# A change to a kernel

A Trainium2 kernel in raw Bass. Each change is traced through the code before it is run; then its result is given, and at the end why.

## The inputs

The reference program's inputs, by name, type and shape:

~~~text
x: float32 [1250, 1024]
src: int32 [21250]
dst: int32 [21250]
edge_type_8: int32 [21250]
L0_gnn_weight: float32 [8, 1024, 1024]
L0_gnn_root: float32 [1024, 1024]
L0_gnn_bias: float32 [1024]
L0_gnn_w_gate: float32 [2048, 1024]
L0_gnn_b_gate: float32 [1024]
L0_ffn_gate_w: float32 [8, 1024]
L0_ffn_w1: float32 [8, 1024, 256]
L0_ffn_w2: float32 [8, 256, 1024]
L0_ffn_w3: float32 [8, 1024, 256]
~~~

## The kernel

This version passes the check below. Parts that the changes do not touch are left out, as marked.

~~~python
import numpy as np
import concourse.bass as bass
from concourse import mybir
from contextlib import ExitStack
F32 = mybir.dt.float32
F32R = mybir.dt.float32r
BF16 = mybir.dt.bfloat16
I32 = mybir.dt.int32
U32 = mybir.dt.uint32
ALU = mybir.AluOpType
ACT = mybir.ActivationFunctionType
AX = mybir.AxisListType
P = 128
BANK = 512
# ... lines 15 to 35 left out
def build_program(nc, x, src, dst, edge_type, weight, root, bias, w_gate, b_gate,
                  gate_w, w1, w2, w3, out):
    s = shapes(x, src, weight, w1, gate_w)
    N, D, R, X, H, NT, NP, KC, HC = (s[k] for k in ("N", "D", "R", "X", "H", "NT", "NP", "KC", "HC"))
    E, EFULL, EREST, ECOLS, ET, MT, MTE = (
# ... lines 41 to 46 left out
    with ExitStack() as ctx:
        psum = [ctx.enter_context(nc.psum_tensor(f"bank{i}", [P, BANK], F32)) for i in range(8)]
        def sem(name):
            return ctx.enter_context(nc.semaphore(name))
# ... lines 51 to 54 left out
            def put(self, name, shape, dt):
                n = size[dt] * int(np.prod(shape[1:]))
                n = -(-n // 32) * 32
                assert self.at + n <= self.end, (name, self.at + n - self.end)
                t = nc.alloc_sbuf_tensor_at(name, shape, dt, offset=self.at)
                self.at += n
                return t
        KB = 1024
# ... lines 63 to 71 left out
        ident = keep.put("ident", [P, P], F32)
# ... lines 73 to 89 left out
        XN2 = dram("XN2", (NP, D))
# ... lines 91 to 113 left out
        before = z2t.put("before", [P, NT, ECOLS], F32)
# ... lines 115 to 165 left out
        YB, PLACE_BANK, COUNT_BANK = 4, psum[6], psum[7]
# ... lines 167 to 172 left out
        w_hi, w_lo = sem("w_hi_written"), sem("w_lo_written")
# ... lines 174 to 182 left out
        with nc.Block() as block:
            @block.sync
            def _(sp):
                def load(r, h, q, first=False):
                    n = r * 8 + h * 4 + q
                    if not first:
                        sp.wait_ge(w_lo, n - 1)
# ... lines 190 to 232 left out
            def _(act):
                def split_hi(r, h, q, first=False):
# ... lines 235 to 239 left out
                    nc.scalar.activation(whi[h][:, 2 * q:2 * q + 2, :], place, ACT.Copy).then_inc(w_hi, 1)
                def evacuate(r, h, j, first=False):
                    m = r * 2 * NT + h * NT + j
                    slot = (h * NT + j) % YB
                    act.wait_ge(y_ready, m + 1)
                    if not (first and h * NT + j < YB):
                        act.wait_ge(y_out[slot], 16 * (r * (2 * NT // YB) + (h * NT + j) // YB))
                    nc.scalar.activation(yout[:, slot], psum[slot][:], ACT.Copy).then_inc(y_evac, 1)
# ... lines 248 to 251 left out
                def x_hi(j):
                    for n in (2 * j, 2 * j + 1):
                        g = n % 2
                        act.wait_ge(tr_done, n + 1)
                        nc.scalar.activation(xhi[:, 4 * g:4 * g + 4, j * P:(j + 1) * P],
                                             psum[4 + n % 4][:].rearrange("p (k n) -> p k n", k=4),
                                             ACT.Copy).then_inc(hi_done, 1)
# ... lines 259 to 285 left out
            def _(dve):
                v = nc.vector
                def split_lo(r, h, q):
                    dve.wait_ge(w_hi, r * 8 + h * 4 + q + 1)
                    v.tensor_tensor(wlo[h][:, 2 * q:2 * q + 2, :], staged(r, h, q)[0],
                                    whi[h][:, 2 * q:2 * q + 2, :].bitcast(F32), ALU.subtract).then_inc(w_lo, 1)
# ... lines 292 to 365 left out
                def normalize(g):
# ... lines 367 to 381 left out
                    for j in range(a, b):
                        v.tensor_scalar(x_tile(j), x_tile(j), mean[:, j:j + 1], rstd[:, j:j + 1],
                                        ALU.subtract, ALU.mult).then_inc(norm_ready, 1)
                def x_lo(*tiles):
                    for n in (n for j in tiles for n in (2 * j, 2 * j + 1)):
# ... lines 387 to 389 left out
                        v.tensor_tensor(xlo[at], psum[4 + n % 4][:].rearrange("p (k n) -> p k n", k=4),
                                        xhi[at].bitcast(F32), ALU.subtract).then_inc(lo_done, 1)
# ... lines 392 to 443 left out
            def _(pool):
                built = sem("built")
                nc.gpsimd.memset(ident[:], 0.0).then_inc(built, 1)
# ... lines 447 to 467 left out
                for t in range(ET):
                    nc.gpsimd.indirect_dma_start(
                        out=edge_w[:, t:t + 1], out_offset=None, in_=INV,
                        in_offset=bass.IndirectOffsetOnAxis(ap=edge_key[:, t:t + 1], axis=0)).then_inc(w_gathered, 16)
                for j in range(NT):
                    pool.dma_start(acc[:, j * D:(j + 1) * D], bias.partition_broadcast(P)).then_inc(acc_set, 16)
# ... lines 474 to 476 left out
            def _(pe):
                def product(r, h, j, first=False):
                    m = r * 2 * NT + h * NT + j
                    slot = (h * NT + j) % YB
# ... lines 481 to 485 left out
                    for k in range(KC):
                        if j == 0 and k % 2 == 0:
                            pe.wait_ge(w_lo, r * 8 + h * 4 + k // 2 + 1)
# ... lines 489 to 543 left out
        GR, HR, SR = 5, 3, 4
# ... lines 545 to 550 left out
        w_hi, w_lo, w_free = sem("w3_hi_written"), sem("w3_lo_written"), sem("w3_half_used")
# ... lines 552 to 571 left out
        with nc.Block() as block:
            @block.sync
            def _(sp):
                def load(g, q):
                    n = 4 * (g - 1) + q
                    if n >= 2:
                        sp.wait_ge(w_lo, n - 1)
                    w = root if g < 2 else w_gate[D:2 * D, :]
                    sp.dma_start(stage[:, q % 2], w_rows(w, q, g % 2)).then_inc(w_in[q % 2], 16)
                for g in range(4):
                    for j in range(NT):
# ... lines 583 to 585 left out
                        if j == 2 and g == 3:
                            sp.wait_ge(w_lo, 12)
# ... lines 588 to 601 left out
            def _(pool):
                for t in range(ET + 1):
                    if t < ET:
                        if t >= GR:
                            pool.wait_ge(g_used, t - GR + 1)
                        nc.gpsimd.indirect_dma_start(
                            out=gath[:, t % GR], out_offset=None, in_=Y,
                            in_offset=bass.IndirectOffsetOnAxis(ap=edge_row[:, t:t + 1], axis=0)).then_inc(g_in[t % GR], 16)
# ... lines 610 to 615 left out
            def _(act):
                def split_hi(g, q):
# ... lines 618 to 622 left out
                    nc.scalar.activation(whi[0][:, 2 * q:2 * q + 2, :], stage[:, q % 2], ACT.Copy).then_inc(w_hi, 1)
                def edges_hi(t):
# ... lines 625 to 627 left out
                    nc.scalar.activation(ghi[:, t % HR], gath[:, t % GR], ACT.Copy,
                                         scale=edge_w[:, t:t + 1]).then_inc(g_hi, 1)
                def evacuate(g, j):
                    act.wait_ge(y_ready, g * NT + j + 1)
                    if g * NT + j >= 2:
                        act.wait_ge(y_out[j % 2], 16 * (g * (NT // 2) + j // 2))
                    nc.scalar.activation(yout[:, j % 2], psum[j % 2][:], ACT.Copy).then_inc(y_evac, 1)
# ... lines 635 to 642 left out
            def _(dve):
                v = nc.vector
                def split_lo(g, q):
                    dve.wait_ge(w_hi, 4 * (g - 1) + q + 1)
                    v.tensor_tensor(wlo[0][:, 2 * q:2 * q + 2, :], stage[:, q % 2],
                                    whi[0][:, 2 * q:2 * q + 2, :].bitcast(F32), ALU.subtract).then_inc(w_lo, 1)
                def edges_lo(t):
                    dve.wait_ge(g_hi, t + 1)
                    v.scalar_tensor_tensor(glo[:, t % GR], gath[:, t % GR], edge_w[:, t:t + 1],
                                           ghi[:, t % HR].bitcast(F32), ALU.mult, ALU.subtract).then_inc(g_lo, 1)
# ... lines 653 to 672 left out
            def _(pe):
                def product(g, j, k):
                    if k == 0 and g * NT + j >= 2:
                        pe.wait_ge(y_evac, g * NT + j - 1)
                    if g and j == 0 and k % 2 == 0:
                        pe.wait_ge(w_lo, 4 * (g - 1) + k // 2 + 1)
# ... lines 679 to 686 left out
                def edges(t):
# ... lines 688 to 693 left out
                    for c in range(2):
                        bank = psum[2 + 2 * (n % 3) + c]
                        cols = slice(c * BANK, (c + 1) * BANK)
# ... lines 697 to 736 left out
        w_hi, w_lo = sem("wg_hi_written"), sem("wg_lo_written")
# ... lines 738 to 746 left out
        with nc.Block() as block:
            @block.sync
            def _(sp):
# ... lines 750 to 759 left out
                def load(n):
                    if n >= 6:
                        sp.wait_ge(w_lo, n - 5)
# ... lines 763 to 767 left out
                sp.dma_start(gw_rows[0:X, :], gate_w).then_inc(small_in, 16)
# ... lines 769 to 776 left out
                for j in range(NT + 1):
# ... lines 778 to 789 left out
                    sp.dma_start(XN2[d * P:(d + 1) * P, :], xn2[:, d % 2]).then_inc(xn2_out[d % 2], 16)
# ... lines 791 to 794 left out
            def _(pool):
                pool.wait_ge(rows_in, 16)
                for j in range(NT):
# ... lines 798 to 800 left out
                    nc.gpsimd.tensor_tensor(th[:, i], th[:, i], xn[:, i], ALU.subtract).then_inc(diff_done, 1)
# ... lines 802 to 805 left out
            def _(act):
                def split_hi(n):
# ... lines 808 to 810 left out
                    nc.scalar.activation(wghi[:, 2 * q:2 * q + 2, h * HALF:(h + 1) * HALF], place,
                                         ACT.Copy).then_inc(w_hi, 1)
                def u_part(j):
                    for g in range(2):
# ... lines 815 to 817 left out
                        nc.scalar.activation(uhi[:, j % 2, g * BANK:(g + 1) * BANK], psum[g][:],
                                             ACT.Copy).then_inc(uhi_done, 1)
# ... lines 820 to 822 left out
                    nc.scalar.activation(th[:, j % 2], u[:, j % 2], ACT.Tanh).then_inc(th_done, 1)
                def xt_part(j):
                    for g in range(2):
# ... lines 826 to 828 left out
                        nc.scalar.activation(xn2t[:, 4 * g:4 * g + 4, :],
                                             psum[g][:].rearrange("p (k n) -> p k n", k=4),
                                             ACT.Copy).then_inc(tx_evac, 1)
# ... lines 832 to 837 left out
                nc.scalar.activation(gw_t[:], psum[7][:, 0:KC * X].rearrange("p (k e) -> p k e", e=X),
                                     ACT.Copy).then_inc(gwt_evac, 1)
# ... lines 840 to 847 left out
            def _(dve):
                v = nc.vector
                step = chain(dve)
                def split_lo(n):
                    h, q = n // 4, n % 4
                    dve.wait_ge(w_hi, n + 1)
                    at = (slice(None), slice(2 * q, 2 * q + 2), slice(h * HALF, (h + 1) * HALF))
                    v.tensor_tensor(wglo[at], wg_staged(n)[0], wghi[at].bitcast(F32), ALU.subtract).then_inc(w_lo, 1)
# ... lines 856 to 858 left out
                def u_low(j):
                    for g in range(2):
                        dve.wait_ge(uhi_done, 2 * j + g + 1)
                        at = (slice(None), j % 2, slice(g * BANK, (g + 1) * BANK))
                        v.tensor_tensor(ulo[at], psum[g][:], uhi[at].bitcast(F32), ALU.subtract).then_inc(ulo_done, 1)
                def x_norm(j):
                    i = j % 2
                    dve.wait_ge(x_in[i], 16 * (j // 2 + 1))
                    v.tensor_scalar(xn[:, i], xr[:, i], mean[:, j:j + 1], rstd[:, j:j + 1],
                                    ALU.subtract, ALU.mult).then_inc(xn_done, 1)
                def finish(j):
# ... lines 870 to 898 left out
                    v.tensor_scalar(xn2[:, i], x1[:, i], ag2[:, 0:1], rs[:, 3:4],
                                    ALU.subtract, ALU.mult).then_inc(xn2_done, 1)
# ... lines 901 to 920 left out
            def _(pe):
# ... lines 922 to 933 left out
                def turn_x(j, free):
                    turn(j, xn2, xn2_done, free, tx_done)
                def gate(j, c):
# ... lines 937 to 940 left out
                    for k in range(KC):
                        if j == 0 and k % 2 == 0:
                            pe.wait_ge(w_lo, 4 * c + k // 2 + 1)
                        at, cols = slice(k * P, (k + 1) * P), slice(c * BANK, (c + 1) * BANK)
# ... lines 945 to 949 left out
                def logits(j):
                    pe.wait_ge(tx_evac, 2 * (j + 1))
                    pe.wait_ge(gwt_evac, 1)
                    for k in range(KC):
                        ins = pe.matmul(LOGITS[:, j * X:(j + 1) * X], xn2t[:, k], gw_t[:, k],
                                        start=(k == 0), stop=(k == KC - 1))
# ... lines 956 to 958 left out
                for k in range(KC):
                    ins = pe.transpose(psum[7][:, k * X:(k + 1) * X], gw_rows[0:X, k * P:(k + 1) * P], ident[0:X, 0:X])
                ins.then_inc(gwt_done, 1)
                for j in range(NT):
# ... lines 963 to 965 left out
                    if j >= 2:
                        turn_x(j - 2, lambda g: [(ulo_done, 2 * min(j + 1, NT - 1) + g + 1)])
# ... lines 968 to 970 left out
                for j in (NT - 2, NT - 1):
                    turn_x(j, lambda g: [(tx_evac, 2 * (j - 1) + g + 1)])
                    logits(j)
        z5 = Zone(OFF_T, LIMIT - OFF_T)
        C2 = 2 * NT
        lg = z5.put("lg", [P, NT, X], F32)
        pr = z5.put("pr", [P, NT, X], F32)
# ... lines 978 to 982 left out
        oh_e = z5.put("oh_e", [P, X, C2], BF16)
        bef = z5.put("bef", [P, X, C2], F32)
        wit = z5.put("wit", [P, X, C2], F32)
        ce = z5.put("ce", [P, 4, X], F32)
        ce_i = z5.put("ce_i", [P, 2, X], I32)
        ones_e = z5.put("ones_e", [P, C2], F32)
        pos = z5.put("pos", [P, C2], F32)
        pos_i = z5.put("pos_i", [P, 3, C2], I32)
        p_lo = z5.put("p_lo", [P, C2], F32)
        p_hi = z5.put("p_hi", [P, C2], F32)
        tok_f = z5.put("tok_f", [P, NT], F32)
        poh_lo = z5.put("poh_lo", [P, C2, P], F32R)
        tok_s = z5.put("tok_s", [P, MTE], F32)
        tok_i = z5.put("tok_i", [P, MTE], I32)
# ... lines 997 to 1003 stand in the diff
        te = z5.put("te", [P, 2, MTE], F32)
        tile_expert = z5.put("tile_expert", [P, MTE], I32)
        tile_slot = z5.put("tile_slot", [P, MTE], I32)
        first_tile = z5.put("first_tile", [P, X], I32)
        rt_lg, rt_exp, rt_oh, rt_tot, rt_rank, rt_poh, rt_tok, rt_idx, rt_ready = (
            sem("shifted_logits_ready"), sem("exp_done"), sem("expert_onehot_ready"), sem("expert_totals_done"),
# ... lines 1010 to 1068 stand in the diff
                    at = slice(j * P, min(N, (j + 2) * P))
                    sp.dma_start(out[at, :], X1[at, :]).then_inc(out_stored, 16)
                sp.wait_ge(out_stored, 16 * (NT // 2))
            @block.gpsimd
            def _(pool):
                nc.gpsimd.iota(tok_f[:], pattern=[[P, NT]], base=1, channel_multiplier=1,
# ... lines 1075 to 1085 stand in the diff
                    if i >= 1:
                        pool.wait_ge(ye_out[(i - 1) % 2], 16 * ((i - 1) // 2 + 1))
# ... lines 1088 to 1199 stand in the diff
                step = chain(dve)
                def flat(t):
                    return t.rearrange("p a b -> p (a b)")
                step(v.tensor_reduce(red[:, 0, :], LOGITS[:, 0:NT * X].rearrange("p (j e) -> p j e", e=X), AX.X, ALU.max))
                v.tensor_tensor(lg[:], LOGITS[:, 0:NT * X].rearrange("p (j e) -> p j e", e=X),
                                red[:, 0, :].unsqueeze(2).to_broadcast([P, NT, X]), ALU.subtract).then_inc(rt_lg, 1)
                dve.wait_ge(rt_exp, 1)
                step(v.tensor_reduce(red[:, 1, :], pr[:], AX.X, ALU.add))
                step(v.reciprocal(red[:, 2, :], red[:, 1, :]))
                step(v.tensor_tensor(pr[:], pr[:], red[:, 2, :].unsqueeze(2).to_broadcast([P, NT, X]), ALU.mult))
                for j in range(NT):
                    ins = v.max(top[:, j, :], pr[:, j, :])
                step(ins)
# ... lines 1213 to 1216 left out
                step(v.tensor_scalar(past[:, 0:1], lanes[:], float(LASTP), float(X), ALU.is_ge, ALU.mult))
                step(v.tensor_scalar(sel_f[:, NT - 1, :], sel_f[:, NT - 1, :], past[:, 0:1], None, ALU.add))
                for e in range(X):
# ... lines 1220 to 1223 left out
                TOT = psum[4][:, 0:X * C2].rearrange("p (e c) -> p e c", e=X)
                for e in range(X):
                    ins = v.tensor_tensor_scan(bef[:, e, :], ones_e[:], TOT[:, e, :], 0.0, ALU.mult, ALU.add)
                step(ins)
                step(v.tensor_copy(ce[:, 0, :], bef[:, :, C2 - 1]))
                step(v.tensor_tensor(bef[:], bef[:], TOT, ALU.subtract))
# ... lines 1230 to 1232 left out
                step(v.tensor_tensor_scan(ce[:, 2, :], ones_e[:, 0:X], ce[:, 1, :], 0.0, ALU.mult, ALU.add))
                step(v.tensor_tensor(ce[:, 3, :], ce[:, 2, :], ce[:, 1, :], ALU.subtract))
                step(v.tensor_scalar(te[:, 0, :], iota[:, 0:MTE], float(P), None, ALU.mult))
                step(v.memset(te[:, 1, :], 0.0))
                for e in range(1, X):
                    step(v.scalar_tensor_tensor(te[:, 1, :], te[:, 0, :], ce[:, 3, e:e + 1], te[:, 1, :],
                                                ALU.is_ge, ALU.add))
                step(v.tensor_copy(tile_expert[:], te[:, 1, :]))
                step(v.tensor_scalar(tile_slot[:], tile_expert[:], 1, None, ALU.bitwise_and))
                v.tensor_scalar(first_tile[:], ce[:, 3, :], 1.0 / P, None, ALU.mult).then_inc(rt_ready, 1)
                dve.wait_ge(rt_rank, 1)
                step(v.tensor_tensor(wit[:], bef[:], psum[5][:, 0:X * C2].rearrange("p (e c) -> p e c", e=X), ALU.add))
                step(v.tensor_tensor(wit[:], wit[:], ce[:, 3, :].unsqueeze(2).to_broadcast([P, X, C2]), ALU.add))
                step(v.tensor_tensor(wit[:], wit[:], oh_e[:], ALU.mult))
                step(v.tensor_reduce(pos[:], wit[:].rearrange("p e c -> p c e"), AX.X, ALU.add))
                step(v.tensor_scalar(past[:, 1:2], past[:, 0:1], float(P * 256 // X), None, ALU.mult))
                step(v.tensor_scalar(pos[:, C2 - 2:C2], pos[:, C2 - 2:C2], past[:, 1:2], None, ALU.add))
# ... lines 1250 to 1257 left out
                v.tensor_tensor(sc[:, 1], top[:, :, 0:2], sc[:, 0].bitcast(F32), ALU.subtract)
                step(v.tensor_tensor(tile_hot[:], iota[:, 0:MTE].unsqueeze(1).to_broadcast([P, C2, MTE]),
                                     p_hi[:].unsqueeze(2).to_broadcast([P, C2, MTE]), ALU.is_equal))
                for n, val in enumerate((tok_c[:], sc[:, 0].bitcast(F32), sc[:, 1].bitcast(F32))):
                    v.tensor_tensor(place_val[:, :, n], tile_hot[:],
                                    flat(val).unsqueeze(2).to_broadcast([P, C2, MTE]), ALU.mult)
                for c in range(C2):
                    v.tensor_scalar(poh_lo[:, c], iota[:, 0:P], p_lo[:, c:c + 1], None,
                                    ALU.is_equal).then_inc(rt_poh, 1)
                dve.wait_ge(rt_tok, 1)
                step(v.tensor_scalar(tok_s[:], psum[7][:, 0:MTE], -1.0, 0.0, ALU.add, ALU.max))
                v.tensor_copy(tok_i[:], tok_s[:]).then_inc(rt_idx, 1)
                step(v.tensor_copy(score[:, 1], psum[7][:, 2 * MTE:3 * MTE]))
                step(v.tensor_scalar(lane_row[:], lanes[:], float(NP + 1), None, ALU.add))
                step(v.tensor_tensor(score[:, 0], psum[7][:, MTE:2 * MTE], score[:, 1], ALU.add))
# ... lines 1273 to 1341 stand in the diff
                pe.matmul(psum[4][:, 0:X * C2], ones[:], oh_e[:].rearrange("p e c -> p (e c)"),
                          start=True, stop=True).then_inc(rt_tot, 1)
                pe.matmul(psum[5][:, 0:X * C2], tri[:], oh_e[:].rearrange("p e c -> p (e c)"),
                          start=True, stop=True).then_inc(rt_rank, 1)
                for c in range(C2):
                    pe.wait_ge(rt_poh, c + 1)
# ... lines 1348 to 1414 stand in the diff
    import numpy as _np
    import concourse.bacc as _bacc
    from concourse import mybir as _mybir
    from concourse.bass_utils import run_bass_kernel_spmd as _run
    nc = _bacc.Bacc("TRN2", target_bir_lowering=False, num_devices=1)
    arrays, args = {}, []
    for name in _INS:
        a = _np.ascontiguousarray(inputs[name])
        arrays[f"in_{name}"] = a
        args.append(nc.dram_tensor(f"in_{name}", a.shape, _mybir.dt.from_np(a.dtype), kind="ExternalInput").ap())
    result = nc.dram_tensor("result", inputs["x"].shape, _mybir.dt.float32, kind="ExternalOutput").ap()
    build_program(nc, *args, result)
    r = _run(nc, [arrays], core_ids=[0])
    return r.results[0]["result"]
~~~

## The check

Each version is built for the chip and then run in the instruction-level simulator with its race detector on. The run must end, and the outputs must be finite and agree with the reference within bounds. A version can fail by a data race, a semaphore race, a deadlock, NaN or inf, wrong values, a read of memory that it has not written, or a refusal by the build. The simulator fills memory that was never written with NaN and refuses most reads of bytes that still belong to an earlier tile.

## Change 1, to the kernel above

~~~diff
--- before.py
+++ after.py
@@ -997,7 +997,6 @@
         tok_c = z5.put("tok_c", [P, NT, 2], F32)
         sc = z5.put("sc", [P, 2, NT, 2], F32R)
         score = z5.put("score", [P, 2, MTE], F32)
-        tile_score = z5.put("tile_score", [P, 2], F32)
         lane_row = z5.put("lane_row", [P, 1], F32)
         add_s = z5.put("add_s", [P, 2, MTE], F32)
         add_i = z5.put("add_i", [P, MTE], I32)
@@ -1010,59 +1009,55 @@
             sem("expert_ranks_done"), sem("token_onehots_ready"), sem("tokens_placed"), sem("token_index_ready"),
             sem("tile_expert_ready"))
         rt_iota = sem("token_numbers_ready")
-        w13_at = z5.at
-        w13hi = [z5.put(f"w13hi{i}", [P, KC, 2 * H], F32R) for i in range(2)]
-        w13lo = [z5.put(f"w13lo{i}", [P, KC, 2 * H], F32R) for i in range(2)]
-        w2hi = [z5.put(f"w2hi{i}", [P, HC, D], F32R) for i in range(2)]
-        w2lo = [z5.put(f"w2lo{i}", [P, HC, D], F32R) for i in range(2)]
-        raw_at = z5.at
-        raw13 = z5.put("raw13", [P, 2, KC, 2 * H], F32)
-        raw2 = z5.put("raw2", [P, 2, HC, D], F32)
-        xg = z5.put("xg", [P, 2, D], F32)
+        w13hi = z5.put("w13hi", [P, 2, KC, 2 * H], F32R)
+        w13lo = z5.put("w13lo", [P, 2, KC, 2 * H], F32R)
+        w2hi = z5.put("w2hi", [P, 2, HC, D], F32R)
+        w2lo = z5.put("w2lo", [P, 2, HC, D], F32R)
+        raw13 = z5.put("raw13", [P, KC, 2 * H], F32)
+        raw2 = z5.put("raw2", [P, HC, D], F32)
+        GX = 4
+        late_at = z5.at
+        xg = z5.put("xg", [P, GX, D], F32)
         xthi = z5.put("xthi", [P, 2, D], F32R)
         xtlo = z5.put("xtlo", [P, 2, D], F32R)
-        tile_hot = nc.alloc_sbuf_tensor_at("tile_hot", [P, C2, MTE], F32, offset=z5.at)
-        place_val = nc.alloc_sbuf_tensor_at("place_val", [P, C2, 3, MTE], F32R, offset=z5.at + 4 * C2 * MTE)
-        tanh_h = z5.put("tanh_h", [P, H], F32)
-        act_a = z5.put("act_a", [P, H], F32)
+        xraw = z5.put("xraw", [P, 2, D], F32)
+        tile_hot = nc.alloc_sbuf_tensor_at("tile_hot", [P, C2, MTE], F32, offset=late_at + 16 * KB)
+        place_val = nc.alloc_sbuf_tensor_at("place_val", [P, C2, 3, MTE], F32R,
+                                            offset=late_at + 16 * KB + 4 * C2 * MTE)
+        assert 16 * C2 * MTE <= 24 * KB
+        h_raw = z5.put("h_raw", [P, 2, 2 * H], F32)
+        gate_s = z5.put("gate_s", [P, 2, H], F32)
+        prod_s = z5.put("prod_s", [P, 2, H], F32)
         act_g = z5.put("act_g", [P, 2, H], F32)
         gthi = z5.put("gthi", [P, 2, H], F32R)
         gtlo = z5.put("gtlo", [P, 2, H], F32R)
+        gt_raw = z5.put("gt_raw", [P, H], F32)
         ye = z5.put("ye", [P, 2, D], F32)
-        raw_in = [sem(f"expert_loaded{i}") for i in range(2)]
-        experts_here, tiles_split = sem("experts_here"), sem("tiles_split")
-        ab_hi = [sem(f"w13_hi_written{c}") for c in range(2)]
-        ab_lo = [sem(f"w13_lo_written{c}") for c in range(2)]
-        c_hi, c_lo = sem("w2_hi_written"), sem("w2_lo_written")
-        xg_in = [sem(f"tokens_gathered{i}") for i in range(2)]
-        xt_done, xt_hi, xt_lo = sem("xt_done"), sem("xt_hi"), sem("xt_lo")
-        h_done, ht_done, a_done, g_done = sem("h_done"), sem("h_tanh_done"), sem("h_silu_done"), sem("g_done")
-        gt_done, gt_hi, gt_lo = sem("gt_done"), sem("gt_hi"), sem("gt_lo")
-        ye_done, ye_evac, ye_out = sem("ye_done"), [sem(f"ye_evacuated{i}") for i in range(2)], [
-            sem(f"ye_stored{i}") for i in range(2)]
-        assert (MT - 3) % 2 == 0 and HC == 2 and 2 * H == BANK
-        score_ready, score_here, out_stored = sem("scores_placed"), sem("tile_scores_here"), sem("out_stored")
+        raw13_in, raw2_in = sem("w13_loaded"), sem("w2_loaded")
+        w13_hi, w13_ready = sem("w13_hi_written"), [sem(f"w13_split{c}") for c in range(2)]
+        w2_hi, w2_ready = sem("w2_hi_written"), sem("w2_split")
+        hidden_done, out_done = sem("hidden_tiles_done"), sem("output_tiles_done")
+        xg_in = [sem(f"tokens_gathered{i}") for i in range(GX)]
+        xt_done, xt_hi, xt_raw, xt_lo = sem("xt_done"), sem("xt_hi"), sem("xt_read"), sem("xt_lo")
+        h_tanh, h_read, s_done, p_done, g_done = (
+            sem("h_tanh_done"), sem("h_read"), sem("h_sigmoid_done"), sem("h_product_done"), sem("g_done"))
+        gt_done, gt_hi, gt_read, gt_lo = sem("gt_done"), sem("gt_hi"), sem("gt_read"), sem("gt_lo")
+        ye_done, ye_evac = sem("ye_done"), [sem(f"ye_evacuated{i}") for i in range(2)]
+        ye_out = [sem(f"ye_stored{i}") for i in range(2)]
+        assert HC == 2 and 2 * H == BANK
+        score_ready, out_stored = sem("scores_placed"), sem("out_stored")
         with nc.Block() as block:
             @block.sync
             def _(sp):
-                sp.sem_inc(tiles_split, 1)
                 for e in range(X):
-                    i = e % 2
-                    if e == 2:
-                        sp.wait_ge(raw_in[0], 48)
-                        sp.sem_inc(experts_here, 1)
-                        sp.wait_ge(rt_ready, 1)
-                    if e >= 2:
-                        sp.wait_ge(raw_in[1 - i], 48 * ((e - 1) // 2 + 1))
-                        sp.sem_inc(experts_here, 1)
-                        used = sp.value_load(first_tile[0:1, e - 1:e], min_val=0, max_val=MT)
-                        sp.wait_ge(tiles_split, used + 1)
+                    if e >= 1:
+                        sp.wait_ge(w13_ready[1], e)
                     for n, w in enumerate((w1, w3)):
-                        sp.dma_start(raw13[:, i, :, n * H:(n + 1) * H],
-                                     w[e].rearrange("(k p) n -> p k n", p=P)).then_inc(raw_in[i], 16)
-                    sp.dma_start(raw2[:, i], w2[e].rearrange("(k p) n -> p k n", p=P)).then_inc(raw_in[i], 16)
-                sp.wait_ge(raw_in[(X - 1) % 2], 48 * ((X - 1) // 2 + 1))
-                sp.sem_inc(experts_here, 1)
+                        sp.dma_start(raw13[:, :, n * H:(n + 1) * H],
+                                     w[e].rearrange("(k p) n -> p k n", p=P)).then_inc(raw13_in, 16)
+                    if e >= 1:
+                        sp.wait_ge(w2_ready, e)
+                    sp.dma_start(raw2[:], w2[e].rearrange("(k p) n -> p k n", p=P)).then_inc(raw2_in, 16)
                 sp.wait_ge(ye_out[0], 16 * ((MT + 1) // 2))
                 sp.wait_ge(ye_out[1], 16 * (MT // 2))
                 for j in range(0, NT, 2):
@@ -1075,11 +1070,39 @@
                                allow_small_or_imprecise_dtypes=True).then_inc(rt_iota, 1)
                 pool.wait_ge(rt_idx, 1)
                 def gather(i):
+                    if i >= GX:
+                        pool.wait_ge(xt_done, 2 * (i - GX + 1))
+                    nc.gpsimd.indirect_dma_start(
+                        out=xg[:, i % GX], out_offset=None, in_=XN2,
+                        in_offset=bass.IndirectOffsetOnAxis(ap=tok_i[:, i:i + 1], axis=0)).then_inc(xg_in[i % GX], 16)
+                def lo_x(i):
+                    s = i % 2
                     if i >= 2:
-                        pool.wait_ge(xt_done, 2 * (i - 1))
-                    nc.gpsimd.indirect_dma_start(
-                        out=xg[:, i % 2], out_offset=None, in_=XN2,
-                        in_offset=bass.IndirectOffsetOnAxis(ap=tok_i[:, i:i + 1], axis=0)).then_inc(xg_in[i % 2], 16)
+                        pool.wait_ge(hidden_done, i)
+                    for g in range(2):
+                        at = slice(g * BANK, (g + 1) * BANK)
+                        pool.wait_ge(xt_hi, 2 * i + g + 1)
+                        pool.wait_ge(xt_raw, 2 * i + g + 1)
+                        nc.gpsimd.tensor_tensor(xtlo[:, s, at], xraw[:, s, at], xthi[:, s, at].bitcast(F32),
+                                                ALU.subtract).then_inc(xt_lo, 1)
+                def lo_g(i):
+                    s = i % 2
+                    pool.wait_ge(gt_hi, i + 1)
+                    pool.wait_ge(gt_read, i + 1)
+                    if i >= 2:
+                        pool.wait_ge(out_done, i)
+                    nc.gpsimd.tensor_tensor(gtlo[:, s], gt_raw[:], gthi[:, s].bitcast(F32),
+                                            ALU.subtract).then_inc(gt_lo, 1)
+                def silu(i):
+                    s = i % 2
+                    pool.wait_ge(h_read, i + 1)
+                    nc.gpsimd.tensor_tensor(prod_s[:, s], h_raw[:, s, 0:H], h_raw[:, s, H:2 * H],
+                                            ALU.mult).then_inc(p_done, 1)
+                    pool.wait_ge(p_done, i + 1)
+                    pool.wait_ge(s_done, i + 1)
+                    if i >= 2:
+                        pool.wait_ge(gt_done, i - 1)
+                    nc.gpsimd.tensor_tensor(act_g[:, s], prod_s[:, s], gate_s[:, s], ALU.mult).then_inc(g_done, 1)
                 def add_out(i):
                     for c in range(2):
                         pool.wait_ge(ye_evac[c], i + 1)
@@ -1088,112 +1111,79 @@
                     nc.gpsimd.indirect_dma_start(
                         out=X1, out_offset=bass.IndirectOffsetOnAxis(ap=add_i[:, i:i + 1], axis=0),
                         in_=ye[:, i % 2], in_offset=None, compute_op=ALU.add).then_inc(ye_out[i % 2], 16)
-                def put_score(i):
-                    nc.gpsimd.tensor_copy(tile_score[:, i % 2:i % 2 + 1], score[:, 0, i:i + 1]).then_inc(score_here, 1)
-                gather(0)
-                gather(1)
+                for i in range(GX):
+                    gather(i)
+                lo_x(0)
+                lo_x(1)
+                silu(0)
                 pool.wait_ge(score_ready, 1)
-                put_score(0)
-                put_score(1)
                 for i in range(MT):
-                    slot = pool.value_load(tile_slot[0:1, i:i + 1], min_val=0, max_val=1)
-                    pool.wait_ge(c_hi, i + 1)
-                    nc.gpsimd.tensor_tensor(w2lo[i % 2][:], raw2[:, bass.ds(slot, 1)].rearrange("p a k n -> p (a k) n"),
-                                            w2hi[i % 2][:].bitcast(F32), ALU.subtract).then_inc(c_lo, 1)
                     if i + 2 < MT:
-                        gather(i + 2)
-                    pool.wait_ge(c_lo, i + 1)
-                    for c in range(2):
-                        pool.wait_ge(ab_lo[c], i + 1)
-                    pool.sem_inc(tiles_split, 1)
+                        lo_x(i + 2)
+                    if i + GX < MT:
+                        gather(i + GX)
+                    lo_g(i)
                     if i >= 1:
                         add_out(i - 1)
-                        if i + 1 < MT:
-                            put_score(i + 1)
+                    if i + 1 < MT:
+                        silu(i + 1)
                 add_out(MT - 1)
             @block.scalar
             def _(act):
                 a = nc.scalar
                 act.wait_ge(rt_lg, 1)
                 a.activation(pr[:], lg[:], ACT.Exp).then_inc(rt_exp, 1)
-                def slot_of(i):
-                    return act.value_load(tile_slot[0:1, bass.ds(i, 1)], min_val=0, max_val=1)
-                def expert_of(i):
-                    return act.value_load(tile_expert[0:1, bass.ds(i, 1)], min_val=0, max_val=X - 1)
-                def hi_ab(i, s, c, slot, expert, first=False):
-                    if c == 0:
-                        act.wait_ge(experts_here, expert + 1)
-                        if not first:
-                            act.wait_ge(h_done, i - 1)
-                    a.activation(w13hi[s][:, 4 * c:4 * c + 4, :],
-                                 raw13[:, bass.ds(slot, 1), 4 * c:4 * c + 4, :].rearrange("p a k n -> p (a k) n"),
-                                 ACT.Copy).then_inc(ab_hi[c], 1)
-                def hi_c(i, s, slot, first=False):
-                    if not first:
-                        act.wait_ge(ye_done, 2 * (i - 1))
-                    a.activation(w2hi[s][:], raw2[:, bass.ds(slot, 1)].rearrange("p a k n -> p (a k) n"),
-                                 ACT.Copy).then_inc(c_hi, 1)
-                def hi_x(i, s, first=False):
+                def turned_x(i):
+                    s = i % 2
+                    if i >= 2:
+                        act.wait_ge(hidden_done, i)
+                        act.wait_ge(xt_lo, 2 * (i - 1))
                     for g in range(2):
+                        at = slice(g * BANK, (g + 1) * BANK)
                         act.wait_ge(xt_done, 2 * i + g + 1)
-                        if not first:
-                            act.wait_ge(h_done, i - 1)
-                        a.activation(xthi[:, s, g * BANK:(g + 1) * BANK], psum[2 + g][:], ACT.Copy).then_inc(xt_hi, 1)
-                def tanh(i, s, first=False):
-                    act.wait_ge(h_done, i + 1)
-                    if not first:
-                        act.wait_ge(a_done, i)
-                    a.activation(tanh_h[:], psum[s][:, 0:H], ACT.Tanh, scale=0.5).then_inc(ht_done, 1)
-                def hi_g(i, s, first=False):
+                        a.activation(xthi[:, s, at], psum[2 + g][:], ACT.Copy).then_inc(xt_hi, 1)
+                        a.activation(xraw[:, s, at], psum[2 + g][:], ACT.Copy).then_inc(xt_raw, 1)
+                def gate_h(i):
+                    s = i % 2
+                    act.wait_ge(hidden_done, i + 2)
+                    if i >= 2:
+                        act.wait_ge(g_done, i - 1)
+                    a.activation(gate_s[:, s], psum[s][:, 0:H], ACT.Tanh, scale=0.5).then_inc(h_tanh, 1)
+                    a.activation(h_raw[:, s], psum[s][:], ACT.Copy).then_inc(h_read, 1)
+                    act.wait_ge(h_tanh, i + 1)
+                    a.activation(gate_s[:, s], gate_s[:, s], ACT.Copy, bias=0.5, scale=0.5).then_inc(s_done, 1)
+                def turned_g(i):
+                    s = i % 2
                     act.wait_ge(gt_done, i + 1)
-                    if not first:
-                        act.wait_ge(ye_done, 2 * (i - 1))
+                    if i >= 2:
+                        act.wait_ge(out_done, i)
                     a.activation(gthi[:, s], psum[4][:, 0:H], ACT.Copy).then_inc(gt_hi, 1)
-                def evacuate(i, s, first=False):
-                    act.wait_ge(ye_done, 2 * i + 1)
-                    if not first:
-                        act.wait_ge(ye_out[s], 16 * ((i - s) // 2 if isinstance(i, int) else i_half[s]))
-                    act.wait_ge(score_here, i + 1)
-                    a.activation(ye[:, s, 0:BANK], psum[5][:], ACT.Copy,
-                                 scale=tile_score[:, s:s + 1]).then_inc(ye_evac[0], 1)
-                i_half = [0, 0]
-                act.wait_ge(rt_ready, 1)
-                slot, expert = slot_of(0), expert_of(0)
-                for c in range(2):
-                    hi_ab(0, 0, c, slot, expert, True)
-                hi_c(0, 0, slot, True)
-                slot, expert = slot_of(1), expert_of(1)
-                for c in range(2):
-                    hi_ab(1, 1, c, slot, expert, True)
-                hi_x(0, 0, True)
-                tanh(0, 0, True)
-                hi_x(1, 1, True)
-                def step5(i, s, two=True, one=True, n=None):
-                    if one:
-                        slot_c = slot_of(i + 1)
-                    if two:
-                        slot, expert = slot_of(i + 2), expert_of(i + 2)
-                    if n != 0:
-                        evacuate(i - 1, 1 - s, n in (1, 2))
-                    hi_g(i, s, n in (0, 1))
-                    if one:
-                        hi_c(i + 1, 1 - s, slot_c, n == 0)
-                    if two:
-                        hi_ab(i + 2, s, 0, slot, expert)
-                        hi_ab(i + 2, s, 1, slot, expert)
-                    if one:
-                        tanh(i + 1, 1 - s)
-                    if two:
-                        hi_x(i + 2, s)
-                for n in range(3):
-                    step5(n, n % 2, n=n)
-                with act.Fori(1, (MT - 3) // 2) as n:
-                    i_half[1], i_half[0] = n, n
-                    step5(2 * n + 1, 1)
-                    step5(2 * n + 2, 0)
-                step5(MT - 2, 1, two=False)
-                step5(MT - 1, 0, two=False, one=False)
-                evacuate(MT - 1, 0)
+                    if i >= 1:
+                        act.wait_ge(gt_lo, i)
+                    a.activation(gt_raw[:], psum[4][:, 0:H], ACT.Copy).then_inc(gt_read, 1)
+                def evacuate(i):
+                    s = i % 2
+                    for c in range(2):
+                        if c == 0:
+                            act.wait_ge(ye_done, i + 1)
+                        else:
+                            act.wait_ge(out_done, i + 2)
+                        if i >= 2:
+                            act.wait_ge(ye_out[s], 16 * (i // 2))
+                        if i == 0 and c == 0:
+                            act.wait_ge(score_ready, 1)
+                        a.activation(ye[:, s, c * BANK:(c + 1) * BANK], psum[5 + c][:], ACT.Copy,
+                                     scale=score[:, 0, i:i + 1]).then_inc(ye_evac[c], 1)
+                turned_x(0)
+                turned_x(1)
+                gate_h(0)
+                for i in range(MT):
+                    if i + 2 < MT:
+                        turned_x(i + 2)
+                    turned_g(i)
+                    if i + 1 < MT:
+                        gate_h(i + 1)
+                    evacuate(i)
             @block.vector
             def _(dve):
                 v = nc.vector
@@ -1273,69 +1263,25 @@
                 step(v.tensor_scalar(add_s[:, 0], psum[7][:, 0:MTE], 0.5, lane_row[:], ALU.is_lt, ALU.mult))
                 step(v.scalar_tensor_tensor(add_s[:, 1], psum[7][:, 0:MTE], -1.0, add_s[:, 0], ALU.add, ALU.add))
                 v.tensor_copy(add_i[:], add_s[:, 1]).then_inc(score_ready, 1)
-                def slot_of(i):
-                    return dve.value_load(tile_slot[0:1, bass.ds(i, 1)], min_val=0, max_val=1)
-                def lo_ab(i, s, c, slot):
-                    dve.wait_ge(ab_hi[c], i + 1)
-                    v.tensor_tensor(w13lo[s][:, 4 * c:4 * c + 4, :],
-                                    raw13[:, bass.ds(slot, 1), 4 * c:4 * c + 4, :].rearrange("p a k n -> p (a k) n"),
-                                    w13hi[s][:, 4 * c:4 * c + 4, :].bitcast(F32), ALU.subtract).then_inc(ab_lo[c], 1)
-                def lo_x(i, s):
-                    for g in range(2):
-                        dve.wait_ge(xt_hi, 2 * i + g + 1)
-                        at = (slice(None), s, slice(g * BANK, (g + 1) * BANK))
-                        v.tensor_tensor(xtlo[at], psum[2 + g][:], xthi[at].bitcast(F32), ALU.subtract).then_inc(xt_lo, 1)
-                def silu(i, s, first=False):
-                    dve.wait_ge(ht_done, i + 1)
-                    v.scalar_tensor_tensor(act_a[:], tanh_h[:], 1.0, psum[s][:, 0:H], ALU.add, ALU.mult).then_inc(a_done, 1)
-                    dve.wait_ge(a_done, i + 1)
-                    if not first:
-                        dve.wait_ge(gt_done, i - 1)
-                    v.scalar_tensor_tensor(act_g[:, s], act_a[:], 0.5, psum[s][:, H:2 * H],
-                                           ALU.mult, ALU.mult).then_inc(g_done, 1)
-                def lo_g(i, s):
-                    dve.wait_ge(gt_hi, i + 1)
-                    v.tensor_tensor(gtlo[:, s], psum[4][:, 0:H], gthi[:, s].bitcast(F32), ALU.subtract).then_inc(gt_lo, 1)
-                dve.wait_ge(rt_ready, 1)
-                slot = slot_of(0)
-                for c in range(2):
-                    lo_ab(0, 0, c, slot)
-                lo_x(0, 0)
-                slot = slot_of(1)
-                for c in range(2):
-                    lo_ab(1, 1, c, slot)
-                silu(0, 0, True)
-                lo_x(1, 1)
-                i_half = [0, 0]
-                def evacuate(i, s, first=False):
-                    dve.wait_ge(ye_done, 2 * i + 2)
-                    if not first:
-                        dve.wait_ge(ye_out[s], 16 * ((i - s) // 2 if isinstance(i, int) else i_half[s]))
-                    dve.wait_ge(score_here, i + 1)
-                    v.tensor_scalar(ye[:, s, BANK:D], psum[6][:], tile_score[:, s:s + 1], None,
-                                    ALU.mult).then_inc(ye_evac[1], 1)
-                def step5(i, s, two=True, one=True, n=None):
-                    if two:
-                        slot = slot_of(i + 2)
-                    if n != 0:
-                        evacuate(i - 1, 1 - s, n in (1, 2))
-                    lo_g(i, s)
-                    if two:
-                        lo_ab(i + 2, s, 0, slot)
-                    if one:
-                        silu(i + 1, 1 - s, n == 0)
-                    if two:
-                        lo_x(i + 2, s)
-                        lo_ab(i + 2, s, 1, slot)
-                for n in range(3):
-                    step5(n, n % 2, n=n)
-                with dve.Fori(1, (MT - 3) // 2) as n:
-                    i_half[1], i_half[0] = n, n
-                    step5(2 * n + 1, 1)
-                    step5(2 * n + 2, 0)
-                step5(MT - 2, 1, two=False)
-                step5(MT - 1, 0, two=False, one=False)
-                evacuate(MT - 1, 0)
+                for e in range(X):
+                    s = e % 2
+                    tiles_before = None
+                    if e >= 2:
+                        tiles_before = dve.value_load(first_tile[0:1, e - 1:e], min_val=0, max_val=MT)
+                        dve.wait_ge(hidden_done, tiles_before + 1)
+                    dve.wait_ge(raw13_in, 32 * (e + 1))
+                    for c in range(2):
+                        at = slice(4 * c, 4 * c + 4)
+                        v.tensor_copy(w13hi[:, s, at], raw13[:, at]).then_inc(w13_hi, 1)
+                        dve.wait_ge(w13_hi, 2 * e + c + 1)
+                        v.tensor_tensor(w13lo[:, s, at], raw13[:, at], w13hi[:, s, at].bitcast(F32),
+                                        ALU.subtract).then_inc(w13_ready[c], 1)
+                    if e >= 2:
+                        dve.wait_ge(out_done, tiles_before + 1)
+                    dve.wait_ge(raw2_in, 16 * (e + 1))
+                    v.tensor_copy(w2hi[:, s], raw2[:]).then_inc(w2_hi, 1)
+                    dve.wait_ge(w2_hi, e + 1)
+                    v.tensor_tensor(w2lo[:, s], raw2[:], w2hi[:, s].bitcast(F32), ALU.subtract).then_inc(w2_ready, 1)
             @block.tensor
             def _(pe):
                 pe.wait_ge(rt_oh, 1)
@@ -1348,67 +1294,83 @@
                     ins = pe.matmul(psum[7][:, 0:3 * MTE], poh_lo[:, c], place_val[:, c].rearrange("p a t -> p (a t)"),
                                     start=(c == 0), stop=(c == C2 - 1))
                 ins.then_inc(rt_tok, 1)
-                def turn_x(i, s, first=False):
-                    pe.wait_ge(xg_in[s], 16 * (i // 2 + 1 if isinstance(i, int) else half_of[s] + 1))
+                def expert_of(i):
+                    return pe.value_load(tile_expert[0:1, i:i + 1], min_val=0, max_val=X - 1)
+                def slot_of(i):
+                    return pe.value_load(tile_slot[0:1, i:i + 1], min_val=0, max_val=1)
+                def turn_x(i):
+                    pe.wait_ge(xg_in[i % GX], 16 * (i // GX + 1))
                     for g in range(2):
-                        if not first:
-                            pe.wait_ge(xt_lo, 2 * (i - 1) + g + 1)
+                        if i >= 1:
+                            pe.wait_ge(xt_hi, 2 * (i - 1) + g + 1)
+                            pe.wait_ge(xt_raw, 2 * (i - 1) + g + 1)
                         for k in range(4):
                             c = 4 * g + k
-                            ins = pe.transpose(psum[2 + g][:, k * P:(k + 1) * P], xg[:, s, c * P:(c + 1) * P], ident[:])
+                            ins = pe.transpose(psum[2 + g][:, k * P:(k + 1) * P], xg[:, i % GX, c * P:(c + 1) * P],
+                                               ident[:])
                         ins.then_inc(xt_done, 1)
-                def hidden(i, s, c, first=False):
-                    pe.wait_ge(ab_lo[c], i + 1)
-                    pe.wait_ge(xt_lo, 2 * (i + 1))
-                    if not first:
-                        pe.wait_ge(g_done, i - 1)
+                def hidden(i, c, expert, slot):
+                    s = i % 2
+                    pe.wait_ge(w13_ready[c], expert + 1)
+                    if c == 0:
+                        pe.wait_ge(xt_lo, 2 * (i + 1))
+                        if i >= 2:
+                            pe.wait_ge(h_tanh, i - 1)
+                            pe.wait_ge(h_read, i - 1)
                     for k in range(4 * c, 4 * c + 4):
                         at = slice(k * P, (k + 1) * P)
-                        pe.matmul(psum[s][:], xthi[:, s, at], w13hi[s][:, k], start=(k == 0), stop=False)
-                        pe.matmul(psum[s][:], xthi[:, s, at], w13lo[s][:, k], start=False, stop=False)
-                        ins = pe.matmul(psum[s][:], xtlo[:, s, at], w13hi[s][:, k], start=False, stop=(k == KC - 1))
+                        w_hi = w13hi[:, bass.ds(slot, 1), k].rearrange("p a n -> p (a n)")
+                        w_lo = w13lo[:, bass.ds(slot, 1), k].rearrange("p a n -> p (a n)")
+                        pe.matmul(psum[s][:], xthi[:, s, at], w_hi, start=(k == 0), stop=False)
+                        pe.matmul(psum[s][:], xthi[:, s, at], w_lo, start=False, stop=False)
+                        ins = pe.matmul(psum[s][:], xtlo[:, s, at], w_hi, start=False, stop=(k == KC - 1))
                     if c == 1:
-                        ins.then_inc(h_done, 1)
-                def turn_g(i, s, first=False):
+                        ins.then_inc(hidden_done, 1)
+                def turn_g(i):
+                    s = i % 2
                     pe.wait_ge(g_done, i + 1)
-                    if not first:
-                        pe.wait_ge(gt_lo, i)
+                    if i >= 1:
+                        pe.wait_ge(gt_hi, i)
+                        pe.wait_ge(gt_read, i)
                     for k in range(HC):
                         ins = pe.transpose(psum[4][:, k * P:(k + 1) * P], act_g[:, s, k * P:(k + 1) * P], ident[:])
                     ins.then_inc(gt_done, 1)
-                def outputs(i, s, first=False):
-                    pe.wait_ge(c_lo, i + 1)
+                def outputs(i, expert, slot):
+                    s = i % 2
+                    pe.wait_ge(w2_ready, expert + 1)
                     pe.wait_ge(gt_lo, i + 1)
                     for c in range(2):
-                        if not first:
+                        if i >= 1:
                             pe.wait_ge(ye_evac[c], i)
+                        cols = slice(c * BANK, (c + 1) * BANK)
                         for k in range(HC):
-                            at, cols = slice(k * P, (k + 1) * P), slice(c * BANK, (c + 1) * BANK)
-                            pe.matmul(psum[5 + c][:], gthi[:, s, at], w2hi[s][:, k, cols], start=(k == 0), stop=False)
-                            pe.matmul(psum[5 + c][:], gthi[:, s, at], w2lo[s][:, k, cols], start=False, stop=False)
-                            ins = pe.matmul(psum[5 + c][:], gtlo[:, s, at], w2hi[s][:, k, cols], start=False,
-                                            stop=(k == HC - 1))
-                        ins.then_inc(ye_done, 1)
-                half_of = [0, 0]
-                turn_x(0, 0, True)
-                hidden(0, 0, 0, True)
-                hidden(0, 0, 1, True)
-                turn_x(1, 1)
-                def step5(i, s, two=True, one=True, first=False):
-                    turn_g(i, s, first)
-                    if one:
-                        hidden(i + 1, 1 - s, 0, first)
-                        hidden(i + 1, 1 - s, 1, first)
-                    if two:
-                        turn_x(i + 2, s)
-                    outputs(i, s, first)
-                step5(0, 0, first=True)
-                with pe.Fori(0, (MT - 3) // 2) as n:
-                    half_of[1], half_of[0] = n + 1, n + 2
-                    step5(2 * n + 1, 1)
-                    step5(2 * n + 2, 0)
-                step5(MT - 2, 1, two=False)
-                step5(MT - 1, 0, two=False, one=False)
+                            at = slice(k * P, (k + 1) * P)
+                            w_hi = w2hi[:, bass.ds(slot, 1), k, cols].rearrange("p a n -> p (a n)")
+                            w_lo = w2lo[:, bass.ds(slot, 1), k, cols].rearrange("p a n -> p (a n)")
+                            pe.matmul(psum[5 + c][:], gthi[:, s, at], w_hi, start=(k == 0), stop=False)
+                            pe.matmul(psum[5 + c][:], gthi[:, s, at], w_lo, start=False, stop=False)
+                            ins = pe.matmul(psum[5 + c][:], gtlo[:, s, at], w_hi, start=False, stop=(k == HC - 1))
+                        ins.then_inc(ye_done if c == 0 else out_done, 1)
+                pe.sem_inc(hidden_done, 1)
+                pe.sem_inc(out_done, 1)
+                turn_x(0)
+                pe.wait_ge(rt_ready, 1)
+                expert, slot = expert_of(0), slot_of(0)
+                hidden(0, 0, expert, slot)
+                turn_x(1)
+                hidden(0, 1, expert, slot)
+                for i in range(MT):
+                    if i + 2 < MT:
+                        turn_x(i + 2)
+                    if i + 1 < MT:
+                        next_expert, next_slot = expert_of(i + 1), slot_of(i + 1)
+                        hidden(i + 1, 0, next_expert, next_slot)
+                    turn_g(i)
+                    if i + 1 < MT:
+                        hidden(i + 1, 1, next_expert, next_slot)
+                    outputs(i, expert, slot)
+                    if i + 1 < MT:
+                        expert, slot = next_expert, next_slot
 _INS = ["x", "src", "dst", "edge_type_8", "L0_gnn_weight", "L0_gnn_root", "L0_gnn_bias", "L0_gnn_w_gate",
         "L0_gnn_b_gate", "L0_ffn_gate_w", "L0_ffn_w1", "L0_ffn_w2", "L0_ffn_w3"]
 def kernel(**inputs):
~~~

### Trace

1. The diff, in order.
- Allocation: `tile_score` goes. `w13hi/lo` and `w2hi/lo` become single tensors with a slot axis of 2. `raw13` and `raw2` lose their second buffer. `xg` gets `GX = 4` slots. `xraw`, `h_raw`, `gate_s`, `prod_s` and `gt_raw` are new. `tile_hot` and `place_val` move to `late_at + 16 * KB`.
- Semaphores: a new set, with `hidden_done` and `out_done` offset by one through `pe.sem_inc`.
- SP: loads each expert into a single raw buffer.
- Pool: gathers, `lo_x`, `lo_g`, `silu`, `add_out`.
- ACT: `turned_x`, `gate_h`, `turned_g`, and both halves of `evacuate`.
- DVE: weight splitting per expert; its loop over tiles and its `rt_ready` wait go.
- PE: loops unrolled; the weight slot comes from `value_load`.

2. Space. With KC=8, 2H=512, HC=2 and D=1024 (banks `2 + g` and `c*BANK` cover D), old KiB from `w13hi` on: weights 96, raw 48, xg 8, xthi 8, xtlo 8, tanh 1, act_a 1, act_g 2, gthi 2, gtlo 2, ye 8, total 184. New: 96 + 24 + 16 + 8 + 8 + 8 + 4 + 2 + 2 + 2 + 2 + 2 + 1 + 8 = 183. The total shrinks, so it fits.

3. Do the overlaid tensors clash? `xg` is 16 KiB, so `tile_hot` starts at `xthi`, and 24 KiB covers xthi, xtlo and xraw; `assert 16 * C2 * MTE <= 24 * KB` bounds it. The first write there is ACT's after `xt_done`, which needs a gather, which needs `rt_idx`, which DVE raises after `rt_tok`, the last placement matmul. All readers of the overlay are finished by then. Closed.

4. Weight loads. SP at e=0 loads raw13 (32 increments) and raw2 (16). At e=1 it waits `w13_ready[1]` >= 1, raised after DVE's last read of raw13 for expert 0, then `w2_ready` >= 1. DVE waits `raw13_in` >= 32*(e+1). No later load is in flight when that count is met, so partial counts cannot mix.

5. Slot reuse. At e=2 DVE reads `first_tile[0:1, 1:2]` and waits `hidden_done` >= first+1. `pe.sem_inc(hidden_done, 1)` makes the value tiles done plus one, so all tiles before expert 1's first are done, which are all readers of slot 0. A tile t below start[e-1] has expert at most e-2 by the `is_ge` count, so those tiles need only weights already split. w2 uses `out_done` in the same way.

6. Is `first_tile` visible to DVE's own load, now that `dve.wait_ge(rt_ready, 1)` is gone? The write raises only `rt_ready`. After it come many `step(...)` calls on DVE, each waiting for a later instruction to complete. The Trainium skill has VectorE as strict FIFO, with the drain before the next op and one intervening op removing staleness. The later waited instructions cover it. The same shape appears with `sc[:, 1]`, unstepped, then a stepped `tile_hot`, then a read. Closed.

7. Can weight order deadlock PE? PE issues `hidden(i + 1, 0)` before `outputs(i)`. Suppose tile i+1 is the first of expert e. It needs w13 of e, which waits `hidden_done` >= first[e-1]+1 (at most i+2, met), and behind w2 of e-1, which waits `out_done` >= first[e-2]+1. If first[e-2] <= i, only outputs up to i-1 are needed, already issued. If experts e-2 and e-1 are both empty (e >= 3), then first[e-2] = i+1 and outputs(i) is needed: a cycle. It needs two consecutive empty experts, improbable with top-2 routing over many tokens. The data is not printed; a residual risk.

8. PE, Pool and ACT, first trips. PE: turn_x(0), hidden(0,0) waits `xt_lo` >= 2 from Pool's lo_x(0), which needs ACT's `xt_hi`, `xt_raw`. turn_x(1) needs `xt_hi`, `xt_raw` >= 1 and 2. hidden(0,1) gives `hidden_done` = 2. ACT gate_h(0) waits 2. Pool silu(0) gives `g_done` = 1, then waits `score_ready`, which DVE raises before any weight split. PE i=0: turn_x(2), hidden(1,0) with `xt_lo` >= 4 from lo_x(1), turn_g(0), hidden(1,1), outputs(0). Pool i=0: lo_x(2) needs ACT turned_x(2), which needs `hidden_done` >= 2 and `xt_lo` >= 2; gather(4) needs `xt_done` >= 2; lo_g(0) follows turned_g(0). silu(1) needs gate_h(1) at `hidden_done` >= 3. All progress.

9. Middle trip i=2. ACT evacuate(2) waits `ye_out[0]` >= 16, from add_out(0), issued in Pool's trip 1. Pool add_out(1) in trip 2 waits evacuate(1), ACT's trip 1. No cycle. Last trip: turned_g(MT-1), evacuate(MT-1), add_out(MT-1); SP waits both `ye_out` totals, (MT+1)//2 and MT//2 stores. Matches.

10. Buffer reuse. xthi(i): ACT waits `hidden_done` >= i (tile i-2 read) and `xt_lo` >= 2(i-1), which also frees xraw. xtlo: Pool waits `hidden_done` >= i. gthi and gtlo: `out_done` >= i. gt_raw: `gt_lo` >= i. h_raw, gate_s: `g_done` >= i-1, and prod_s follows through `h_read`. act_g: `gt_done` >= i-1. xg slot: `xt_done` >= 2(i-GX+1) covers tile i-GX. ye: `ye_out[s]` >= 16*(i//2). Each closes.

11. Banks. 0/1: PE waits `h_tanh` and `h_read` >= i-1, the two ACT reads. 2/3: both ACT reads of i-1. 4: `gt_hi` and `gt_read` >= i. 5/6: `ye_evac[c]` >= i. DVE's earlier reads of banks 4, 5, 6 and 7 precede its weight splits, which hidden and outputs wait for. DVE no longer reads PSUM in the tile phase. No collision.

12. Legality and values. Pool operands are all SBUF, as GpSimd cannot access PSUM. Moving operands with a register slot reduce to [P, 512]. `gate_s` = 0.5*tanh(h/2)+0.5 waits `h_tanh`; times h1*h3 gives silu(h1)*h3. An immediate bias and scale are allowed on an ACTIVATE. `score` is stepped before `score_ready`, and ACT waits for that before scaling. PE reads `tile_expert` and `tile_slot` after `rt_ready`.

13. Semaphores. `hidden_done` and `out_done` rise only from PE: the sequencer increment is issued before any counted matmul of this phase, and matmuls complete in order. Each gather slot has its own semaphore. Accumulating stores keep the wait on the previous `ye_out` printed in `add_out`. No ambiguous wait found.

14. Weighing. The riskiest new access is DVE overwriting a weight slot read through a register by PE; `dve.wait_ge(hidden_done, tiles_before + 1)` and its `out_done` twin close it. The only failure found needs two neighbouring empty experts and would be a hang. The forecast is a pass.

Verdict before the run: it passes the check (chance of passing: 82 in 100).

### Result

The version passed the check. It also gave the right result on a Trainium2 chip.

## Why change 1 passed

A near version failed with a data race:

~~~text
RaceCondition: Single-core race (core 0)
WRITE(w2hi_15280) without proper synchronization with prior op READ(w2hi_15280) which is PE instruction #6879, but this WRITE is only synchronized with PE instructions through #6864.
Prior Instruction I-17748 :  PE Matmult out=[dt.float32@bank5_set:[[512, 128], [1, 512]]] in=[dt.float32r@w2hi_15280_set:R[PE_tmp_17742][[4096, 128], [1, 512]], dt.float32r@gtlo_15295_set:[[512, 128], [1, 128]]] start_tensor_calc=False stop_tensor_calc=False tile_size=(128, 128) tile_position=(0, 0) 
[cut]
~~~

From that version to this one:

~~~diff
--- before.py
+++ after.py
@@ -1165,5 +1165,8 @@
                     s = i % 2
                     for c in range(2):
-                        act.wait_ge(ye_done, 2 * i + c + 1)
+                        if c == 0:
+                            act.wait_ge(ye_done, i + 1)
+                        else:
+                            act.wait_ge(out_done, i + 2)
                         if i >= 2:
                             act.wait_ge(ye_out[s], 16 * (i // 2))
@@ -1348,5 +1351,5 @@
                             pe.matmul(psum[5 + c][:], gthi[:, s, at], w_lo, start=False, stop=False)
                             ins = pe.matmul(psum[5 + c][:], gtlo[:, s, at], w_hi, start=False, stop=(k == HC - 1))
-                        ins.then_inc(ye_done, 1)
+                        ins.then_inc(ye_done if c == 0 else out_done, 1)
                 pe.sem_inc(hidden_done, 1)
                 pe.sem_inc(out_done, 1)
@@ -1367,5 +1370,4 @@
                         hidden(i + 1, 1, next_expert, next_slot)
                     outputs(i, expert, slot)
-                    pe.sem_inc(out_done, 1)
                     if i + 1 < MT:
                         expert, slot = next_expert, next_slot
~~~

The likeliest break is the reuse of a weight slot. PE reads `w2hi` through a register slot, while DVE overwrites the same slot for expert `e` after `dve.wait_ge(out_done, tiles_before + 1)`. The wait is sound only if `out_done` means that the matmuls have completed.

Here it does: `ins.then_inc(ye_done if c == 0 else out_done, 1)` puts the increment on the last matmul of the `c == 1` half. PE matmuls complete in program order, so that increment also covers the tile's earlier reads. The opening `pe.sem_inc(out_done, 1)` only adds a constant one, so the value is finished tiles plus one. Accordingly, ACT waits for `i + 2` before it evacuates the second half.

The near version raised `out_done` with a standalone `pe.sem_inc(out_done, 1)` after `outputs(i, expert, slot)`. The deciding rule is on the Trainium skill's PSUM page: a sequencer instruction waits for prior instructions to be dispatched, not completed, so its increment is no completion signal. The message agrees: the `w2hi` write was ordered only through PE #6864, while the read was PE #6879, a matmul of `gtlo` with `w2hi`. The writer is not named; it is likely DVE's `v.tensor_copy(w2hi[:, s], raw2[:])`.

The trace in hindsight. The forecast was right. Steps 5 and 13 decided it: step 5 ties each slot overwrite to tiles done, and step 13 separates the early sequencer increment from the counted matmuls, which complete in order. The recounts hold: 184 against 183 KiB in step 2, `hidden_done` = 2 after the first tile in step 8, and `ye_out[0]` at 16 in step 9.

Step 7's cycle, two consecutive empty experts between used ones, follows from the code. The passing version has it: the run settles only that these inputs do not meet it; other inputs were not run. Its "improbable" rested on a guess about the data. Step 6 rested partly on `chain`, whose body is left out.

To carry over. When a PE semaphore lets another engine overwrite a matmul operand, check that each counted increment is attached to the last matmul that reads it or to a later one; a trailing `pe.sem_inc` with no covering wait or drain before it is no completion signal. An opening `pe.sem_inc` that merely offsets the count is sound if every wait includes that offset.
